# A change to a kernel

A Trainium2 kernel in raw Bass. Each change is traced through the code before it is run; then its result is given, and at the end why.

## The inputs

The reference program's inputs, by name, type and shape:

~~~text
L0_attn_query: float32 [2, 1024, 128]
L0_attn_Wq: float32 [128, 128]
L0_attn_Wk: float32 [128, 128]
L0_attn_Wv: float32 [128, 128]
L0_attn_Wo: float32 [128, 128]
L0_attn_lambda_q1: float32 [4]
L0_attn_lambda_k1: float32 [4]
L0_attn_lambda_q2: float32 [4]
L0_attn_lambda_k2: float32 [4]
L0_attn_subln_w: float32 [8]
L0_ffn_W1: float32 [512, 128]
L0_ffn_b1: float32 [512]
L0_ffn_W2: float32 [128, 512]
L0_ffn_b2: float32 [128]
L0_ffn_scale: float32 []
L0_c: float32 [2, 128]
L0_wmod: float32 [128, 768]
L1_attn_wq_w: float32 [128, 128]
L1_attn_wq_b: float32 [128]
L1_attn_wk_w: float32 [128, 128]
L1_attn_wk_b: float32 [128]
L1_attn_wv_w: float32 [128, 128]
L1_attn_wv_b: float32 [128]
L1_attn_wo_w: float32 [128, 128]
L1_attn_wo_b: float32 [128]
L1_ffn_W_r: float32 [128, 128]
L1_ffn_W_k: float32 [128, 128]
L1_ffn_W_v: float32 [128, 128]
L1_ffn_mu_r: float32 [128]
L1_ffn_mu_k: float32 [128]
L1_c: float32 [2, 128]
L1_wmod: float32 [128, 768]
L2_attn_w_kv_down: float32 [128, 128]
L2_attn_w_kv_up: float32 [128, 2048]
L2_attn_w_q: float32 [128, 1024]
L2_attn_w_out: float32 [1024, 128]
L2_ffn_router_w: float32 [64, 128]
L2_ffn_e_bias: float32 [64]
L2_ffn_gate_w: float32 [64, 128, 64]
L2_ffn_up_w: float32 [64, 128, 64]
L2_ffn_down_w: float32 [64, 64, 128]
L2_ffn_sh_gate_w: float32 [128, 256]
L2_ffn_sh_up_w: float32 [128, 256]
L2_ffn_sh_down_w: float32 [256, 128]
L2_c: float32 [2, 128]
L2_wmod: float32 [128, 768]
L3_attn_Wq: float32 [128, 128]
L3_attn_Wk: float32 [128, 128]
L3_attn_Wv: float32 [128, 128]
L3_attn_Wo: float32 [128, 128]
L3_attn_norm_const: float32 [1, 16, 1, 1]
L3_ffn_W1: float32 [512, 128]
L3_ffn_b1: float32 [512]
L3_ffn_W2: float32 [128, 512]
L3_ffn_b2: float32 [128]
L3_ffn_scale: float32 []
L3_c: float32 [2, 128]
L3_wmod: float32 [128, 768]
~~~

## The kernel

This version passes the check below. Parts that the changes do not touch are left out, as marked.

~~~python
import math
import numpy as np
import concourse.bass as bass
from concourse import mybir
from contextlib import ExitStack
F32 = mybir.dt.float32
BF16 = mybir.dt.bfloat16
ALU = mybir.AluOpType
ACT = mybir.ActivationFunctionType
X_AXIS = mybir.AxisListType.X
C = 128
B = 2
T = 1024
N = B * T
CW = 512
# ... lines 16 to 25 left out
E = 64
# ... lines 27 to 29 left out
PH = 64
HALF = T // 2
class Programs:
    def __init__(self, sp=None, pool=None, pe=None, act=None, dve=None):
        self.sp, self.pool, self.pe, self.act, self.dve = sp, pool, pe, act, dve
# ... lines 35 to 61 left out
class NormSems:
    def __init__(self, nc):
        sem = lambda n: nc.alloc_semaphore("norm_" + n)
# ... lines 65 to 68 left out
class SetupSems:
    def __init__(self, nc):
        sem = lambda n: nc.alloc_semaphore("setup_" + n)
        self.ones_done, self.cast_loaded, self.centre_done = sem("ones_done"), sem("cast_loaded"), sem("centre_done")
        self.ident_loaded, self.x_loaded = sem("ident_loaded"), [sem("x%d_loaded" % i) for i in range(3)]
class Residents:
    def __init__(self, nc):
        sb = lambda n, s, d=F32: nc.alloc_sbuf_tensor(n + "_res", s, d)
# ... lines 77 to 82 left out
        self.identb = sb("identb", [128, 128], BF16)
# ... lines 84 to 91 left out
        self.ps = nc.alloc_psum_tensor("ps", [128, 8, CW], F32)
        self.norm_sems, self.setup_sems = NormSems(nc), SetupSems(nc)
class Weights:
    def __init__(self, nc, ctx, name):
        self.nc, self.ctx, self.name, self.loads = nc, ctx, name, []
        self.loaded = nc.alloc_semaphore(name + "weights_loaded")
# ... lines 98 to 104 left out
    @property
    def count(self):
        return 16 * len(self.loads)
class Attn:
    def __init__(self, nc, name, rows, dim, groups, heads_of_group, mask):
# ... lines 110 to 122 stand in the diff
def chunk(c):
    return c // 2, slice((c % 2) * CW, (c % 2) * CW + CW)
class Modulation:
    PARTS = (slice(0, 1), slice(1, 2), slice(2, LAYERS))
    def __init__(self, nc, ctx):
        sb = lambda n, s: ctx.enter_context(nc.sbuf_tensor("mod_" + n, s, F32))
# ... lines 129 to 132 left out
        sems = lambda n, count: [nc.alloc_semaphore(f"mod_{n}{part}") for part in range(count)]
        self.loaded, self.products, self.step = sems("loaded", 2), sems("products", 2), sems("step", 2)
        self.silu_done, self.cT_loaded = nc.alloc_semaphore("mod_silu"), nc.alloc_semaphore("mod_cT_loaded")
        self.n_loads = [0, 0]
        self.STEPS = 7
def modulation_programs(R, M, part, bank=0):
    layers = M.PARTS[part]
    n = layers.stop - layers.start
    PRODUCTS = n * 6
    late = min(part, 1)
    loaded, silu_done, products, step = M.loaded[late], M.silu_done, M.products[late], M.step[late]
    turn = max(part - 1, 0)
    base = M.STEPS * turn
    mod, gate = R.mod[:, layers], R.gate[:, layers.start * 2 * B:layers.stop * 2 * B]
    made = R.ps[:, bank, 0:n * 6 * B].rearrange("p (l k b) -> p l k b", l=n, k=6)
    def on_pe(pe, share=0, shares=1):
        lo, hi = PRODUCTS * share // shares, PRODUCTS * (share + 1) // shares
        if share == 0:
            pe.wait_ge(loaded, 16 * M.n_loads[late])
            pe.wait_ge(silu_done, 1)
        for i in range(lo, hi):
            l, k = i // 6, i % 6
            last = pe.matmul(R.ps[:, bank, i * B:(i + 1) * B], M.w[:, layers.start + l, k * C:(k + 1) * C],
                             M.sil[:, layers.start + l, :], start=True, stop=True)
        if hi == PRODUCTS:
            last.then_inc(products, 1)
    def copy_act(act):
        act.wait_ge(products, turn + 1)
        act.activation(mod, made, ACT.Copy).then_inc(step, 1)
    def copy_dve(dve):
        dve.wait_ge(products, turn + 1)
# ... lines 164 to 179 left out
def setup_stage(nc, R, M, dram, W):
# ... lines 181 to 188 left out
    M.n_loads = [1, len(late_loads)]
    def on_sp(sp):
        for sem, dst, src in loads:
            sp.dma_start(dst, src).then_inc(sem, 16)
    def late_sp(sp):
        for sem, dst, src in late_loads:
            sp.dma_start(dst, src).then_inc(sem, 16)
    def on_pool(pool):
# ... lines 197 to 200 left out
        pool.dma_start(R.identb[:], dram["ident"]).then_inc(S.cast_loaded, 16)
# ... lines 202 to 211 left out
    return Programs(sp=on_sp, pool=on_pool, act=on_act, dve=on_dve), Programs(sp=late_sp)
# ... lines 213 to 215 left out
class Norm:
    def __init__(self, R, layer, half, W, ready, load_table=True, pool_program=None, chunks=NC):
        S = R.norm_sems
        self.R, self.layer, self.half, self.W, self.ready = R, layer, half, W, ready
# ... lines 220 to 222 left out
        S.rows = self.n0
    def centre(self, pe, c):
        R, S = self.R, self.R.norm_sems
# ... lines 226 to 229 left out
        R, S = self.R, self.R.norm_sems
        pe.wait_ge(S.squared, self.n0 + c + 1)
        pe.matmul(R.ps[:, c, :], R.ones[:], R.sq[:, c, :], start=True, stop=True).then_inc(S.var, 1)
    def apply(self, dve, c):
        R, S = self.R, self.R.norm_sems
        b, t = chunk(c)
        shift, scale1, _g = mod_cols(R, self.layer, self.half, b)
# ... lines 237 to 245 left out
        R, S = self.R, self.R.norm_sems
# ... lines 247 to 249 left out
        R, S = self.R, self.R.norm_sems
# ... lines 251 to 263 left out
        return Programs(sp=self.on_sp, pool=self.pool_program, act=self.on_act)
# ... lines 265 to 296 left out
def h_block(R, tb):
    b, s = tb // 8, tb % 8
# ... lines 299 to 302 left out
def load_rows(A, idx, slot, operand, queue, parts=range(3), loaded=None):
    rows = 4 * A.dim // A.row_tiles
    dst = (A.q, A.k)[operand]
    b, first = idx // (A.groups // B), idx % (A.groups // B) * 4 * A.dim
    for part in parts:
        for i in range(6):
            if PART_OF[operand][i] == part:
                for rt in range(A.row_tiles):
                    f = first + rt * rows
                    queue.dma_start(dst[1 + i:122 + i:8, slot, rt, :], A.parts[f:f + rows, operand, part, b, :])\
                         .then_inc(loaded or A.ld[slot], 16)
def load_mask(A, idx, slot, queue):
# ... lines 315 to 322 stand in the diff
def init_operands(A, stage):
    two_ones = float(np.array([0x3F803F80], np.uint32).view(np.float32)[0])
    def program(pool):
        two = slice(2 * stage, 2 * stage + 2)
# ... lines 327 to 357 left out
def project_stage(nc, R, ctx, W, A, layer, join, modulation, last_chunk=None):
    pre = f"pj{layer}"
    bias = A.mask
    sb = lambda n, s, d=F32: ctx.enter_context(nc.sbuf_tensor(pre + n, s, d))
# ... lines 362 to 364 left out
    A.mrow = sb("mrow", [1, B, T], BF16)
    sem = lambda n: nc.alloc_semaphore(pre + n)
    scaled, qk, part1, rested, part2, part3, vp = (
        sem(n) for n in ("scaled", "qk", "part1", "rested", "part2", "part3", "vp"))
# ... lines 369 to 373 left out
    VALUES = (0, 1, 6, 7)
    A.cleared = [(v_done[0], 8), (S.logged, n0 + NC) if last_chunk else (rested, 4)]
    A.v_done, A.modulation, A.split, A.mask_set = v_done, modulation, (third, 4), mask_set
    A.first_split = (part3, 4)
    A.projected, full = (part1, 2 * NC), R.rstd
    def part_waits(queue, part, o):
        queue.wait_ge((part1, part2, part3)[part], 3 + o)
    def on_sp(sp):
        sp.wait_ge(A.inited[0], A.n_inited[0])
        for part in range(2):
            part_waits(sp, part, 0)
            load_rows(A, 0, 0, 0, sp, (part,))
            if bias and part == 0:
                sp.wait_ge(mask_set, 1)
                load_mask(A, 0, 0, sp)
    def on_pool(pool):
        pool.wait_ge(A.inited[0], A.n_inited[0])
        part_waits(pool, 0, 1)
        load_rows(A, 0, 0, 1, pool, (0,), A.pool_ld)
        part_waits(pool, 2, 0)
        load_rows(A, 0, 0, 0, pool, (2,), A.pool_ld)
# ... lines 395 to 397 left out
    def second_parts(pool):
        for n in range(4, 9):
            if n < 8:
# ... lines 401 to 403 left out
                pool.tensor_tensor(full[:, n - 4, :], full[:, n - 4, :], parts[:, o, 0, b, t], ALU.subtract).then_inc(taken, 1)
            if n > 4:
# ... lines 406 to 408 left out
                pool.tensor_tensor(parts[:, o, 2, b, t], full[:, n - 5, :], parts[:, o, 1, b, t], ALU.subtract).then_inc(third, 1)
    A.second_parts = second_parts
    def on_pe(pe):
        def values(c, blocks=range(4)):
# ... lines 413 to 415 left out
            for i in blocks:
                last = pe.matmul(R.ps[:, VALUES[c], i * C:(i + 1) * C], h_block(R, 4 * c + i), w[:, 2, :],
                                 start=True, stop=True)
            if blocks[-1] == 3:
                last.then_inc(vp, 1)
# ... lines 421 to 426 left out
        def second_batch(c, o, halves=range(2)):
# ... lines 428 to 430 left out
            for half in halves:
                t = slice(half * (CW // 2), (half + 1) * (CW // 2))
                last = pe.matmul(R.ps[:, 4 + o, t], w[:, o, :], h_chunk(R, c)[:, t], start=True, stop=True)
            if halves[-1] == 1:
                last.then_inc(qk, 1)
# ... lines 436 to 446 left out
        A.among_maxima = {4: lambda: second_batch(3, 0, range(0, 1)), 5: lambda: second_batch(3, 0, range(1, 2)),
                          6: lambda: second_batch(3, 1, range(0, 1)), 7: lambda: second_batch(3, 1, range(1, 2))}
        slots = [*range(8, 14)] if last_chunk else [*range(4), *range(8, 16)]
        def share(i):
            if i == 0:
                pe.wait_ge(v_done[1], 4)
            modulation[0](pe, i, len(slots))
        for i, slot in enumerate(slots):
# ... lines 455 to 466 left out
    def on_act(act):
# ... lines 468 to 497 left out
        for part in (1, 2):
            part_waits(act, part, 1)
            load_rows(A, 0, 0, 1, act, (part,))
# ... lines 501 to 520 left out
    join.prepare = scale_weights
    def on_dve(dve):
# ... lines 523 to 535 left out
        for n in range(5):
            if n < 4:
# ... lines 538 to 540 left out
                if bias:
                    dve.scalar_tensor_tensor(rest[:, n, :], R.ps[:, n, :], bqk[:, n % 2:n % 2 + 1], first,
                                             ALU.add, ALU.subtract).then_inc(rested, 1)
                else:
                    dve.tensor_tensor(rest[:, n, :], R.ps[:, n, :], first, ALU.subtract).then_inc(rested, 1)
            if n:
# ... lines 547 to 549 left out
                dve.tensor_tensor(parts[:, m % 2, 2, b, t], rest[:, m, :], parts[:, m % 2, 1, b, t],
                                  ALU.subtract).then_inc(part3, 1)
# ... lines 552 to 563 left out
        if layer == 1:
            decay_programs(R, W)[1](dve)
    return Programs(sp=on_sp, pool=on_pool, pe=on_pe, act=on_act, dve=on_dve)
def softmax_stage(nc, R, ctx, W, A):
    pre, RT, ROWS, D, NG = A.name, A.row_tiles, A.rows, A.dim, A.groups
# ... lines 569 to 578 stand in the diff
    rec = R.xc
    packed = sb("packed", [128, 2, 32])
# ... lines 581 to 591 stand in the diff
                                            for w in ("den_out", "den_packed", "rec_out", "rec_in")]
    logged, inverted, divided, last_rec = (sem(n) for n in ("logged", "inverted", "divided", "last_rec"))
    gathered = [sem("gathered%d" % i) for i in range(2)]
    combined, map_squared = sem("combined"), sem("map_squared")
    A.map_squared = map_squared
    den_dram, rec_dram = (nc.dram_tensor(pre + n, [2, 8, CW], F32, kind="Internal").ap() for n in ("den", "rec"))
    def place(u):
        return u // 4, (u % 4) // 2, u % 2, (u // 4 % 2) * 2 + u % 2
    def rows_of(j):
        r = head_row(A, j)
        return slice(r, r + ROWS), (ROWS * j) // 128
# ... lines 603 to 618 stand in the diff
    def quotient(n):
        return A.on[:, n % 2, :] if A.maps else A.on[:, n // 2, n % 2 * CW:n % 2 * CW + CW]
    def dve_bank(*what):
        return 2 * (turn_no[what] % 2)
    A.divided, A.last_bank = (divided, 2 * PAIRS), dve_bank("spread")
    def filled(*what):
        return 2 * turn_no[what] + 2
    def emptied(*what):
# ... lines 627 to 634 stand in the diff
        sp.wait_ge(A.inited[1], A.n_inited[1])
        for g in (2, 3):
            load_group(A, g, g, sp)
# ... lines 638 to 643 stand in the diff
            sp.dma_start(den_dram[c], o[8::16, c, :]).then_inc(den_out[c], 16)
            sp.wait_ge(den_out[c], times)
# ... lines 646 to 657 stand in the diff
                    load_mask(A, 2 * kk - 1, (kk - 1) % 2 * 2 + 1, sp)
            if A.maps:
                b, pair = n // 2 // (PAIRS // B), n // 2 % (PAIRS // B)
                sp.wait_ge(divided, n + 1)
                for g in range(2):
# ... lines 663 to 674 stand in the diff
            if g >= 2:
                pool.wait_ge(pv_done, 8 * ((g // 2 - 1) * 4 + 2 + g % 2 + 1))
            slot = g % 2
# ... lines 678 to 696 stand in the diff
                pool.wait_ge(gathered[n % 2], 128 * (n // 2))
            pool.tensor_tensor(quotient(n), o[:, n % 2, :], rec[:, n % 2, :], ALU.mult).then_inc(divided, 1)
        stage_v(0)
        A.second_parts(pool)
        split(0)
        stage_v(1)
        for u in range(UNITS - 1):
            kk, chunk_i, g, _s = place(u)
            if chunk_i == 1 and g == 1 and kk + 1 < PAIRS:
                stage_v(2 * (kk + 1))
            if chunk_i == 0 and g == 0 and kk:
# ... lines 708 to 715 left out
    def on_pe(pe):
        def wait_bank(*what):
            if turn_no[what] >= 2:
                pe.wait_ge(bank_free, turn_no[what] - 1)
            return dve_bank(*what)
        def p1_slot(u, i):
            kk, chunk_i, g, slot = place(u)
# ... lines 723 to 729 stand in the diff
            t0 = chunk_i * CW + tb * 128
            for d in (1, 0):
# ... lines 732 to 753 stand in the diff
            if half == 0:
                if s == 0 and g == 0 and u:
                    pe.wait_ge(pv_out, u // 2)
                if s == 0 and chunk_i == 0:
                    pe.wait_ge(v_ready, kk * 2 + g + 1)
                pe.wait_ge(exp_done, u * 32 + (4 * s + 4))
            for j in range(4):
                last = pe.matmul(R.ps[32 * j:32 * j + 32, 6, cols], vst[:, g, s, j * HG // 4, :],
                                 p[:, s % 2, j, cols], start=(g == 0 and s == 0 and half == 0),
                                 stop=(g == 1 and s == 7 and half == 1))
            if half:
                last.then_inc(pv_done, 1)
        def spread():
            pe.wait_ge(pv_out, 2 * PAIRS)
            pe.matmul(R.ps[:, wait_bank("spread"), :], den_spread[:], o[:, 1, :], start=True, stop=True).then_inc(bank_full, 2)
        pe.wait_ge(W.loaded, W.count)
        for i in range(16):
            if i < 2:
                pe.wait_ge(*A.cleared[i])
# ... lines 773 to 788 stand in the diff
                score(u, s, 0)
                if slots[0]:
                    p1_slot(*slots[0])
                score(u, s, 1)
                if before[0] >= 0:
                    pv(*before, 0)
                score(u, s, 2)
                if slots[1]:
                    p1_slot(*slots[1])
# ... lines 798 to 805 stand in the diff
        A.last_products, A.last_spread = last_products, spread
    def on_act(act):
        def take(kk, c):
            act.wait_ge(pv_done, 8 * (4 * kk + 2 * c + 2))
# ... lines 810 to 818 left out
        for u in range(UNITS):
            for s in range(8):
                if u * 8 + s >= 2:
                    act.wait_ge(pv_done, u * 8 + s - 1)
                for e in range(4):
                    n = u * 32 + 4 * s + e
                    act.wait_ge(p2_full, n + 1)
                    act.activation(p[:, s % 2, e, :], R.ps[:, score_bank(n), :], ACT.Exp).then_inc(exp_done, 1)
# ... lines 827 to 832 left out
        def last_reciprocal():
            act.wait_ge(bank_full, filled("spread"))
            act.wait_ge(divided, 2 * PAIRS - 2)
            act.activation(rec[:, 1, :], R.ps[:, dve_bank("spread"), :], ACT.Ln).then_inc(last_rec, 1)
            act.wait_ge(last_rec, 1)
            act.activation(rec[:, 1, :], rec[:, 1, :], ACT.Exp, scale=-1.0).then_inc(last_rec, 1)
        A.last_take, A.last_reciprocal = lambda: take(PAIRS - 1, 1), last_reciprocal
    def on_dve(dve):
        def reduce(u, i):
# ... lines 842 to 860 stand in the diff
            if A.maps:
                dve.wait_ge(gathered[1], 128 * (PAIRS - 1))
# ... lines 863 to 885 stand in the diff
            for c, rows in COMBINED:
                b, t = chunk(c)
                halves = (b + 1) * (PAIRS // B) - (c == 3)
                dve.wait_ge(gathered[c % 2], 128 * halves)
                dve.scalar_tensor_tensor(R.rstd[rows, c, :], A.maps[rows, 1, b, t], W.cols[rows, 4:5], A.maps[rows, 0, b, t],
                                         ALU.mult, ALU.add).then_inc(combined, 1)
        A.last_divide = divide_last
    return Programs(sp=on_sp, pool=on_pool, pe=on_pe, act=on_act, dve=on_dve)
def lambda_programs(W):
# ... lines 895 to 898 left out
    def dots_dve(dve):
# ... lines 900 to 902 left out
        dve.tensor_reduce(dots[:], prod[:], X_AXIS, ALU.add).then_inc(step, 1)
    def on_dve(dve):
        dve.wait_ge(exped, 1)
        dve.tensor_tensor(cols[:, 3:4], dots[:, 1:2], dots[:, 0:1], ALU.subtract).then_inc(step, 1)
        dve.wait_ge(step, 3)
        dve.tensor_scalar(cols[:, 4:5], cols[:, 3:4], LAMBDA_INIT, None, ALU.subtract).then_inc(step, 1)
# ... lines 909 to 916 left out
def diff_out_stage(nc, R, ctx, W, A, join):
    sb = lambda n, s, d=F32: ctx.enter_context(nc.sbuf_tensor("do_" + n, s, d))
    sem = lambda n: nc.alloc_semaphore("do_" + n)
# ... lines 920 to 922 left out
    picked, copied, squared, ms, deviated, inverted, spread, normed, proj, done = (
        sem(n) for n in ("picked", "copied", "squared", "ms", "dev", "inverted", "spread", "normed", "proj", "done"))
    A.finished, join.ready = (done, NC), [(done, c + 1) for c in range(NC)]
    early, late = slice(0, 96), slice(96, 128)
    PICKED, MS = A.last_bank, (2 - A.last_bank, 7)
    SPREAD = (1, 3, 2 - A.last_bank, 1)
    def on_pe(pe):
# ... lines 930 to 936 left out
        for c in range(3):
            last = pe.matmul(R.ps[32 * c:32 * c + 32, MS[0], :], W.head_sum[:], sq[:, c, :], start=True, stop=True)
        last.then_inc(ms, 1)
# ... lines 940 to 978 left out
    def on_dve(dve):
# ... lines 980 to 983 left out
        def result(c):
            b, t = chunk(c)
            dve.wait_ge(proj, c + 1)
            dve.scalar_tensor_tensor(R.x[:, b, t], R.ps[:, 4 + c, :], mod_cols(R, 0, 0, b)[2], R.x[:, b, t],
                                     ALU.mult, ALU.add).then_inc(done, 1)
# ... lines 989 to 1002 left out
def value_out_stage(nc, R, ctx, W, A, join):
    lift = ctx.enter_context(nc.sbuf_tensor("o1lift", [C, B], F32))
    proj, lifted, done = (nc.alloc_semaphore("o1" + n) for n in ("proj", "lifted", "done"))
    join.ready = [(done, c + 1) for c in range(NC)]
    BANK, PARTS = (1, 3, 6, 7), A.groups // 2 // B
    def on_pe(pe):
        def output(c):
            b, t = chunk(c)
            pe.wait_ge(A.divided[0], 2 * PARTS * (b + 1) - 1 + c % 2)
            for i in range(PARTS):
                last = pe.matmul(R.ps[:, BANK[c], :], W.wo[:, i, :], A.on[:, b * PARTS + i, t], start=(i == 0),
                                 stop=(i == PARTS - 1))
            last.then_inc(proj, 1)
# ... lines 1016 to 1032 left out
    def on_dve(dve):
        def result(c):
# ... lines 1035 to 1037 left out
            dve.scalar_tensor_tensor(R.x[:, b, t], R.ps[:, BANK[c], :], mod_cols(R, 1, 0, b)[2], R.x[:, b, t], ALU.mult, ALU.add)\
               .then_inc(done, 1)
# ... lines 1040 to 1051 left out
def out_stage(nc, R, ctx, W, layer, half, name, rhs, parts, w, ready, join):
    proj, done = (nc.alloc_semaphore(name + n) for n in ("proj", "done"))
    join.ready = [(done, c + 1) for c in range(NC)]
    def on_pe(pe):
        pe.wait_ge(W.loaded, W.count)
        for c in range(NC):
            pe.wait_ge(*ready(c))
            for i in range(parts):
                last = pe.matmul(R.ps[:, c, :], w[:, i, :], rhs(i, c), start=(i == 0), stop=(i == parts - 1))
# ... lines 1061 to 1063 left out
            last.then_inc(proj, 1)
# ... lines 1065 to 1072 left out
    def on_dve(dve):
        for c in range(NC):
# ... lines 1075 to 1077 left out
            dve.scalar_tensor_tensor(R.x[:, b, t], R.ps[:, c, :], gate, R.x[:, b, t], ALU.mult, ALU.add).then_inc(done, 1)
# ... lines 1079 to 1081 left out
def lora_stage(nc, R, ctx, W, layer, rows, join):
    pre = f"ff{layer}"
    sb = lambda n, s, d=F32: ctx.enter_context(nc.sbuf_tensor(pre + n, s, d))
    sem = lambda n: nc.alloc_semaphore(pre + n)
# ... lines 1086 to 1092 left out
    turned, copied, spread, outer, eff, up, act_done, down, lifted, done = (
        sem(n) for n in ("turned", "copied", "spread", "outer", "eff", "up", "act", "down", "lifted", "done"))
    if join:
        join.ready = [(done, c + 1) for c in range(NC)]
    W.rows_done, W.eff = done, eff
    S, n0 = R.norm_sems, rows.n0
    def on_pe(pe):
        def turn(b):
            pe.wait_ge(S.out, n0 + 2 * b + 1)
            for i in range(2):
                lt = R.h[:, b, 5 + i:5 + i + 15:2]
                last = pe.transpose(R.ps[0:8, 4 + 2 * b, i * C:(i + 1) * C], lt, R.ident[:])
            last.then_inc(turned, 1)
# ... lines 1106 to 1123 left out
        def downs(c):
            pe.wait_ge(act_done, (c + 1) * HB)
            for hb in range(HB):
                last = pe.matmul(R.ps[:, 4 + c, :], w2e[:, c // 2, hb, :], hid[:, c % 2, hb, :],
                                 start=(hb == 0), stop=(hb == HB - 1))
            last.then_inc(down, 1)
        turn(0)
# ... lines 1131 to 1134 left out
        turn(1)
# ... lines 1136 to 1170 left out
    def on_dve(dve):
# ... lines 1172 to 1203 left out
        for c in range(NC):
# ... lines 1205 to 1207 left out
            dve.scalar_tensor_tensor(R.x[:, b, t], R.ps[:, 4 + c, :], mod_cols(R, layer, 1, b)[2], R.x[:, b, t],
                                     ALU.mult, ALU.add).then_inc(done, 1)
# ... lines 1210 to 1215 left out
def mix_stage(nc, R, ctx, W, rows, join):
    sb = lambda n, s, d=F32: ctx.enter_context(nc.sbuf_tensor("mx_" + n, s, d))
    sem = lambda n: nc.alloc_semaphore("mx_" + n)
# ... lines 1219 to 1224 left out
    inv, part, mix, prod, sig, relu, sqd, vprod, step, done = (
        sem(n) for n in ("inv", "part", "mix", "prod", "sig", "relu", "sqd", "vprod", "step", "done"))
    join.ready = [(done, c + 1) for c in range(NC)]
# ... lines 1228 to 1254 left out
    def on_dve(dve):
# ... lines 1256 to 1258 left out
        for c in range(NC):
# ... lines 1260 to 1264 left out
            for i in range(2):
                dve.tensor_scalar(own[:, i, c, :], h_chunk(R, c), mu[:, i:i + 1], None, ALU.mult).then_inc(part, 1)
                dve.wait_ge(part, 2 * c + i + 1)
# ... lines 1268 to 1272 left out
        for c in range(NC):
# ... lines 1274 to 1279 left out
            dve.tensor_tensor(R.x[:, b, t], R.x[:, b, t], k[:, c, :], ALU.add).then_inc(done, 1)
# ... lines 1281 to 1283 left out
def latent_stage(nc, R, W, lat):
    w = W.down
    prod, done = (nc.alloc_semaphore("lt_" + n) for n in ("prod", "done"))
# ... lines 1287 to 1292 left out
    def on_act(act):
        for c in range(NC):
            b, t = chunk(c)
            act.wait_ge(prod, c + 1)
            act.activation(lat[:, b, t], R.ps[:, c, :], ACT.Copy).then_inc(done, 1)
    return Programs(pe=on_pe, act=on_act)
def causal_stage(nc, R, ctx, W, dram, lat, y):
    pre = "ca"
    sb = lambda n, s, d=F32: ctx.enter_context(nc.sbuf_tensor(pre + n, s, d))
    sem = lambda n: nc.alloc_semaphore(pre + n)
# ... lines 1303 to 1309 left out
    nm = sb("nm", [128, 4])
# ... lines 1311 to 1316 left out
    s_full, max_done, exp_done = sem("s_full"), sem("max_done"), sem("exp_done")
# ... lines 1318 to 1323 left out
    HALVES = (slice(0, PH), slice(PH, 2 * PH))
    PER_STEP = 8
    PER_BATCH = PER_STEP // B
    PAIRS = STEPS * PER_STEP
    def place(n):
        return n // PER_STEP, n % PER_STEP // PER_BATCH, n % PER_BATCH
    def row_tile(n, long):
        return 7 - place(n)[2] if long else place(n)[2]
    def ends_batch(n):
        return n % PER_BATCH == PER_BATCH - 1
    def turns(n, heads, long):
        return [("turn", n, long, heads, half) for half in range(2)]
    def short_turns(n):
        return turns(n, (0, 1), 0)
    def long_turns(n, hh):
        return turns(n, (hh,), 1)
# ... lines 1340 to 1384 left out
    def on_pe(pe):
# ... lines 1386 to 1394 left out
        def project(hp, m):
            if m == 0 and hp >= 2:
                pe.wait_ge(w_loaded[hp % 2], 48 * (hp // 2))
            bank = open_bank(("project", hp, m))
            if m < 8:
                b, t = chunk(m % 4)
                for cols in HALVES:
                    last = pe.matmul(R.ps[cols, bank, :], w[:, hp % 2, m // 4, cols], h_chunk(R, m) if m < 4 else lat[:, b, t],
                                     start=True, stop=True)
                last.then_inc(t_full, 1)
                return
            b, t = chunk(m - 8)
            for i in range(4):
                for cols in HALVES:
                    first = t.start + i * 128 + cols.start
                    last = pe.matmul(R.ps[cols, bank, i * C:(i + 1) * C], lat[:, b, first:first + PH],
                                     w[:, hp % 2, 2, :], start=True, stop=True)
            last.then_inc(t_full, 1)
        def score_part(n, long, c, bank, cols):
            hp, b, j = place(n)
            tb = row_tile(n, long)
            for hh in range(2):
                rows = HALVES[hh]
                last = pe.matmul(R.ps[:, 2 * hh + bank, 0:cols], q[rows, hp % 2, b, tb * 128:(tb + 1) * 128],
                                 k[rows, hp % 2, b, c * CW:c * CW + cols], start=True, stop=True)
                if not long or c:
                    last.then_inc(s_full, 1)
# ... lines 1422 to 1434 left out
        def turn(pair):
            _t, n, long, heads, _half = pair[0]
            banks = [open_bank(what) for what in pair]
            pe.wait_ge(exp_done, scores_of(n, long) + heads[-1] + 1)
            blocks = [(hh, s) for hh in heads for s in range(row_tile(n, long) + 1)]
            for i, (hh, s) in enumerate(blocks):
                for bank, rows in zip(banks, HALVES):
                    last = pe.transpose(R.ps[:, bank, i * PH:(i + 1) * PH], probabilities(n, long)[rows, hh, s * 128:(s + 1) * 128],
                                        R.ident[rows, rows])
                    if i + 1 == len(blocks):
                        last.then_inc(t_full, 1)
        def product(n, long):
            hp, b, j = place(n)
            tb = row_tile(n, long)
# ... lines 1449 to 1453 left out
            for s in range(tb + 1):
                for hh in range(2):
                    last = pe.matmul(R.ps[PH * hh:PH * hh + PH, 6 + tb // 4, (tb % 4) * 128:(tb % 4 + 1) * 128],
                                     v[:, hp % 2, b, s, PH * hh:PH * hh + PH], pT[long][:, hh, s, :],
                                     start=(s == 0), stop=(s == tb))
            last.then_inc(pv_done, 1)
# ... lines 1460 to 1462 left out
        for n in range(-1, PAIRS):
            if n + 2 < PAIRS:
                short_score(n + 2)
            if n >= 0:
                turn(long_turns(n, 0))
            if n + 1 < PAIRS:
                long_score_first(n + 1)
            if n >= 0:
                turn(long_turns(n, 1))
            if n + 1 < PAIRS:
                long_score_rest(n + 1)
                turn(short_turns(n + 1))
# ... lines 1475 to 1492 left out
    def on_act(act):
        def move(what):
            bank = bank_of(what)
            act.wait_ge(t_full, number[what] + 1)
            if what[0] == "project":
                dst, scale = projected(*what[1:])
                act.activation(dst, R.ps[:, bank, :], ACT.Copy, scale=scale).then_inc(t_a, 1)
            else:
                act.activation(*turned(what, R.ps[:, bank, :]), ACT.Copy).then_inc(t_a, 1)
        def exponential(n, long, hh):
            _h, b, _j = place(n)
            tb = row_tile(n, long)
            a = scores_of(n, long) + hh
            act.wait_ge(max_done, a + 1)
            row = probabilities(n, long)[:, hh, 0:(tb + 1) * 128]
            act.activation(row, row, ACT.Exp, bias=nm[:, a % 4:a % 4 + 1], scale=-1.0, accum_out=rs[:, b, tb, hh:hh + 1]).then_inc(exp_done, 1)
        def take_short(n):
            hp, b, _j = place(n)
# ... lines 1511 to 1533 left out
    def on_dve(dve):
        def move(what):
            bank = bank_of(what)
            dve.wait_ge(t_full, number[what] + 1)
            if what[0] == "project":
                dst, scale = projected(*what[1:])
                dve.tensor_scalar(dst, R.ps[:, bank, :], scale, None, ALU.mult).then_inc(t_d, 1)
            else:
                dve.tensor_copy(*turned(what, R.ps[:, bank, :])).then_inc(t_d, 1)
        def maximum(n, long, hh):
            tb = row_tile(n, long)
            a = scores_of(n, long) + hh
            dve.wait_ge(s_full, a + 1)
            if a >= 4:
                dve.wait_ge(exp_done, a - 3)
            cols = (tb + 1) * 128
# ... lines 1550 to 1553 left out
            dve.tensor_tensor_reduce(probabilities(n, long)[:, hh, 0:cols], src, late[:, T - cols:T], -1.0, LARGEST,
                                     ALU.add, ALU.min, nm[:, a % 4:a % 4 + 1]).then_inc(max_done, 1)
        def invert(n):
            b = place(n)[1]
            dve.wait_ge(exp_done, scores_of(n, 1) + 2)
# ... lines 1559 to 1563 left out
        def take_long(n):
            hp, b, _j = place(n)
# ... lines 1566 to 1593 left out
    def on_pool(pool):
        pool.memset(late[:, 0:T - 128], 0.0).then_inc(W.late_loaded, 1)
        for n in range(PER_BATCH - 1, PAIRS, PER_BATCH):
            hp, b, _j = place(n)
# ... lines 1598 to 1602 left out
    return Programs(sp=on_sp, pool=on_pool, pe=on_pe, act=on_act, dve=on_dve)
def moe_stage(nc, R, ctx, W, dram, rows, join):
    sb = lambda n, s, d=F32: ctx.enter_context(nc.sbuf_tensor("ex_" + n, s, d))
    sem = lambda n: nc.alloc_semaphore("ex_" + n)
# ... lines 1607 to 1609 left out
    rw, bias, before, shw = W.rw, W.bias, W.before, W.shw
# ... lines 1611 to 1624 left out
        sem(n) for n in ("prod", "scored", "step", "top", "weighed", "turned", "out_a", "out_d"))
# ... lines 1626 to 1635 left out
    ld = [sem("ld0"), sem("ld1")]
# ... lines 1637 to 1639 left out
        sem(n) for n in ("g_full", "silu", "u_full", "su", "hid", "d", "res"))
    G_BANK, U_BANK = 4, 5
    STEPS = EP // 2
    join.ready = [(res_done, c + 1) for c in range(NC)]
    def on_sp(sp):
        def load(pair, slot):
            sp.dma_start(wg[:, slot, :], dram["ex_gate"][bass.ds(pair * C, C), :]).then_inc(ld[slot], 16)
            sp.dma_start(wu[:, slot, :], dram["ex_up"][bass.ds(pair * C, C), :]).then_inc(ld[slot], 16)
            sp.dma_start(wd[:, slot, :], dram["ex_down"][bass.ds(pair * C, C), :]).then_inc(ld[slot], 16)
        def load_routed(pair, slot):
            for e in range(2):
                sp.dma_start(wb[e * EH:(e + 1) * EH, slot, :],
                             w_dram[bass.ds(pair * 2 + e, 1), :].broadcast_to([EH, N])).then_inc(w_ld[slot], 16)
# ... lines 1653 to 1679 left out
    def on_pe(pe):
        pe.wait_ge(W.loaded, W.count)
        for tb in range(TB):
            if tb % 4 == 0:
                pe.wait_ge(S.out, n0 + tb // 4 + 1)
            last = pe.matmul(R.ps[:, tb // 8, (tb % 8) * E:(tb % 8 + 1) * E], h_block(R, tb), rw[:],
                             start=True, stop=True)
        last.then_inc(prod, 1)
# ... lines 1688 to 1704 left out
        for h in range(2):
            pe.wait_ge(weighed, h + 1)
            for i in range(4):
                last = pe.transpose(R.ps[:, 6 + h, i * 128:(i + 1) * 128],
                                    paired[:, 4 * h + i].rearrange("p b e -> p (b e)"), R.ident[:])
            last.then_inc(turned, 1)
# ... lines 1711 to 1720 left out
        def step(kk, first=False):
            for i in range(8):
                m = kk * 8 + i
                slot, c = i // 4, i % 4
                if c == 0:
                    pe.wait_ge(ld[slot], kk * 48 + 48)
# ... lines 1727 to 1764 left out
        def step(kk, first=False):
# ... lines 1766 to 1774 left out
    def on_dve(dve):
# ... lines 1776 to 1794 left out
        for wd in (2, 1):
            a, b = slice(0, wd), slice(wd, 2 * wd)
# ... lines 1797 to 1808 left out
        tt(g4(gt), other, own, ALU.subtract)
# ... lines 1810 to 1815 left out
        after(dve.tensor_reduce(rank[:], g4(gt), X_AXIS, ALU.add))
        dve.wait_ge(routed, n)
        ts(limit[:], rank[:], 3.5, -4e37, ALU.subtract, ALU.mult)
# ... lines 1819 to 1823 left out
        for tb in range(TB):
            dve.max(top[:, tb, :], masked[:, tb, :]).then_inc(top_step, 1)
        for tb in range(TB):
            dve.wait_ge(top_step, tb + 1)
            dve.match_replace(left[:, tb, :], top[:, tb, :], masked[:, tb, :], -2e38).then_inc(top_step, 1)
# ... lines 1829 to 1843 left out
        def step(kk, first=False):
# ... lines 1845 to 1872 left out
    return Programs(sp=on_sp, pool=on_pool, pe=on_pe, act=on_act, dve=on_dve)
def linear_stage(nc, R, ctx, W, attn):
    sb = lambda n, s, d=F32: ctx.enter_context(nc.sbuf_tensor("la_" + n, s, d))
    sem = lambda n: nc.alloc_semaphore("la_" + n)
# ... lines 1877 to 1884 left out
    kvp, v_copied, k_copied, k_squared, k_sum, k_floor, k_root, k_inverted, k_hat, outer, masked, att, done = (
        sem(n) for n in ("kvp", "v_copied", "k_copied", "k_squared", "k_sum", "k_floor", "k_root", "k_inverted", "k_hat", "outer",
                         "masked", "att", "done"))
# ... lines 1888 to 1894 left out
    def on_pe(pe):
        def project(c):
# ... lines 1897 to 1903 left out
            for a in range(2):
                for i in range(4):
                    last = pe.matmul(R.ps[:, 2 * (c % 2) + a, i * C:(i + 1) * C], h_block(R, 4 * c + i), wkv[:, a, :],
                                     start=True, stop=True)
            last.then_inc(kvp, 1)
        def mean_square(c):
# ... lines 1910 to 1912 left out
            last = pe.matmul(R.ps[32 * c:32 * c + 32, 4, :], W.head_sum[:], q2[:, c, :], start=True, stop=True)
            if c == NC - 1:
                last.then_inc(q_norm, 1)
        def outers(b):
            pe.wait_ge(q_copied, b + 2)
            for g in (2 * b, 2 * b + 1):
                pe.wait_ge(k_hat, g + 1)
                for i in range(4):
                    last = pe.matmul(R.ps[:, 5 + b, 0:C], k[:, 4 * g + i, :], v[:, 4 * g + i, :],
# ... lines 1922 to 2029 left out
    return Programs(sp=on_sp)
def build_program(nc, dram, out):
    R = Residents(nc)
# ... lines 2033 to 2069 left out
        A.v = tile(ctx, A.name + "v", [128, A.groups, 8, A.heads_of_group, 9])
        A.q = tile(ctx, A.name + "q", [128, 4, A.row_tiles, T], BF16)
        A.k = tile(ctx, A.name + "k", [128, 4, A.row_tiles, T], BF16)
    def softmax_results(ctx, A):
        A.parts = tile(ctx, A.name + "parts_sb", [C, 2, 3, B, T], BF16)
        A.on = tile(ctx, A.name + "on", [128, 2, CW] if not A.mask else [128, A.groups // 2, T])
        A.maps = tile(ctx, A.name + "maps", [128, 2, B, T]) if not A.mask else None
# ... lines 2077 to 2084 left out
    def first_half():
        kept = ExitStack()
        M = Modulation(nc, kept)
# ... lines 2088 to 2135 left out
        W.before = W.add("before", [128, GRP * GRP], dram["before"].broadcast_to([128, GRP * GRP]))
# ... lines 2137 to 2180 left out
    for pair in range(4):
# ... lines 2182 to 2244 left out
~~~

## The check

Each version is built for the chip and then run in the instruction-level simulator with its race detector on. The run must end, and the outputs must be finite and agree with the reference within bounds. A version can fail by a data race, a semaphore race, a deadlock, NaN or inf, wrong values, a read of memory that it has not written, or a refusal by the build. The simulator fills memory that was never written with NaN and refuses most reads of bytes that still belong to an earlier tile.

## Change 1, to the kernel above

~~~diff
--- before.py
+++ after.py
@@ -110,13 +110,15 @@
         self.name, self.rows, self.dim, self.groups = name, rows, dim, groups
         self.row_tiles = 4 * rows // 128
         self.heads_of_group, self.mask = heads_of_group, mask
-        self.spare = (7, 15, 23)
+        self.spare_step = rows // 4
+        self.spare_rows = slice(7, 128, self.spare_step)
         self.scale = dim ** -0.5
         self.n_scaled = 2 if mask else 1
         self.ld = [nc.alloc_semaphore(f"{name}ld{i}") for i in range(4)]
         self.pool_ld = nc.alloc_semaphore(name + "pool_ld")
         self.n_loads = 12 * self.row_tiles + (2 if mask else 0)
         self.n_pool_loads = 4 * self.row_tiles
+        self.zero_rows = None
         self.inited = [nc.alloc_semaphore(name + "inited0"), nc.alloc_semaphore(name + "inited1")]
         n = 2 + (2 if mask else 0)
         self.n_inited = [n + 1, n]
@@ -315,8 +317,12 @@
     for r in (0, 64):
         queue.dma_start(A.k[r:r + 1, slot, :, :], A.mrow[:, idx // (A.groups // B), :].unsqueeze(1).broadcast_to([1, A.row_tiles, T]))\
              .then_inc(A.ld[slot], 16)
+def load_queries(A, idx, slot, queue):
+    load_rows(A, idx, slot, 0, queue)
+    if idx >= 4:
+        queue.dma_start(A.q[A.spare_rows, slot, :, :], A.zero_rows[:]).then_inc(A.ld[slot], 16)
 def load_group(A, idx, slot, queue):
-    load_rows(A, idx, slot, 0, queue)
+    load_queries(A, idx, slot, queue)
     load_rows(A, idx, slot, 1, queue)
     if A.mask:
         load_mask(A, idx, slot, queue)
@@ -569,10 +575,10 @@
     HG = A.heads_of_group
     UNITS = 2 * NG
     PAIRS = NG // 2
+    LEAD = 7
     sb = lambda n, s, d=F32: ctx.enter_context(nc.sbuf_tensor(pre + n, s, d))
     sem = lambda n: nc.alloc_semaphore(pre + n)
     q, k, ld = A.q, A.k, A.ld
-    qm = sb("qm", [128, 2, RT, CW], BF16)
     vst = sb("vst", [128, 2, 8, HG, 32])
     p = sb("p", [128, 2, 4, CW])
     o = sb("o", [128, 2, CW])
@@ -581,11 +587,13 @@
     nm = sb("nm", [128, 2, 4, 4, 2])
     m0 = sb("m0", [128, 4, 4])
     m1 = sb("m1", [128, 4, 4])
-    m2 = sb("m2", [128, 4, 4])
-    mt = sb("mt", [128, 4, 4, ROWS], BF16)
+    mt = sb("mt", [128, 4, 4, 4], BF16)
+    mr = sb("mr", [128, 2, 2, 32], BF16)
+    A.zero_rows = sb("zero_rows", [512 // ROWS, RT, T], BF16)
     zero = sb("zero", [128, 8, 9])
     den_spread = W.den_spread
-    bank_full, bank_free, max_ready, mt_ready = sem("bank_full"), sem("bank_free"), sem("max_ready"), sem("mt_ready")
+    bank_full, bank_free = sem("bank_full"), sem("bank_free")
+    mt_step, rows_in = sem("mt_step"), sem("rows_in")
     p2_full, exp_done, pv_done, pv_out = sem("p2_full"), sem("exp_done"), sem("pv_done"), sem("pv_out")
     v_ready, pool_step = sem("v_ready"), sem("pool_step")
     den_out, den_packed, rec_out, rec_in = [[sem("%s%d" % (w, i)) for i in range(2)]
@@ -603,16 +611,11 @@
     def slot_of(i):
         return i // 4, i // 2 % 2, i % 2
     def ahead(u, s):
-        slots = [(u + 1 + n // 16, n % 16) for n in (6 + 2 * s, 7 + 2 * s)]
+        slots = [(u + 1 + n // 16, n % 16) for n in (LEAD + 2 * s, LEAD + 1 + 2 * s)]
         return [x if x[0] < UNITS else None for x in slots]
     def turns_at(u, s):
         return s == 6 and u + 1 < UNITS
-    turns = [("max", 0, i) for i in range(16)] + [("max", 1, i) for i in range(4)] + [("turn", 0)]
-    turns += [("max", 1, i) for i in range(4, 6)]
-    for u in range(UNITS):
-        for s in range(8):
-            turns += [("max", *x) for x in ahead(u, s) if x]
-            turns += [("turn", u + 1)] if turns_at(u, s) else []
+    turns = [("max", u, i) for u in range(UNITS) for i in range(16)]
     turns += [("spread",)]
     turn_no = {what: n for n, what in enumerate(turns)}
     COMBINED = [(0, slice(0, 128)), (1, slice(0, 128)), (3, slice(0, 96)), (2, slice(0, 128))]
@@ -627,8 +630,6 @@
         return turn_no[what] + 1
     def score_bank(n):
         return (4, 5, 7)[n % 3]
-    def bf16_bank(b):
-        return R.ps[:, b, :].bitcast(BF16).rearrange("p (r t) -> p r t", r=2)[:, 0:RT, :]
     def on_sp(sp):
         sp.wait_ge(*A.first_split)
         load_group(A, 1, 1, sp)
@@ -638,6 +639,16 @@
         sp.wait_ge(*A.split)
         if A.mask:
             sp.wait_ge(A.mask_set, B)
+        def maxima_rows(u):
+            _k, chunk_i, _g, slot = place(u)
+            sp.wait_ge(mt_step, 3 * u + 3)
+            for i in range(4):
+                for pair in range(2):
+                    rows = slice(7 + 64 * pair, 64 + 64 * pair, 8) if RT == 1 else A.spare_rows
+                    to = q[rows, slot, pair % RT, chunk_i * CW:chunk_i * CW + CW].rearrange("p (t i r) -> p t i r", t=4, i=4)
+                    sp.dma_start(to[:, :, i, :], mr[32 * i:32 * i + 32, u % 2, pair, :]).then_inc(rows_in, 16)
+        for u in range(3):
+            maxima_rows(u)
         for n in range(2 * PAIRS - 1):
             kk, c, times = n // 2 + 2, n % 2, 16 * (n // 2 + 1)
             sp.wait_ge(pv_out, n + 1)
@@ -646,12 +657,13 @@
             sp.dma_start(packed[:, c, :], den_dram[c].rearrange("r (a t) -> (r a) t", a=16)).then_inc(den_packed[c], 16)
             sp.wait_ge(inverted, n + 1)
             sp.dma_start(rec_dram[c].rearrange("r (a t) -> (r a) t", a=16), packed[:, c, :]).then_inc(rec_out[c], 16)
+            maxima_rows(2 * n + 3)
             sp.wait_ge(rec_out[c], times)
             sp.dma_start(rec[:, c, :], rec_dram[c].unsqueeze(1).broadcast_to([8, 16, CW])).then_inc(rec_in[c], 16)
             if c and kk < PAIRS:
                 sp.wait_ge(exp_done, (kk - 1) * 128)
                 load_group(A, 2 * kk, kk % 2 * 2, sp)
-                load_rows(A, 2 * kk + 1, kk % 2 * 2 + 1, 0, sp)
+                load_queries(A, 2 * kk + 1, kk % 2 * 2 + 1, sp)
             if n >= 2 and not c and kk - 1 < PAIRS:
                 load_rows(A, 2 * kk - 1, (kk - 1) % 2 * 2 + 1, 1, sp)
                 if A.mask:
@@ -663,12 +675,15 @@
                     for j in range(4):
                         r, ch = 32 * j + 16 * g, 32 * pair + 16 * g + 8 * (j // 2)
                         sp.dma_start(A.maps[ch:ch + 8, j % 2, b, c * CW:c * CW + CW], A.on[r:r + 8, c, :]).then_inc(gathered[c], 16)
+            if 2 * n + 4 < UNITS:
+                maxima_rows(2 * n + 4)
     def on_pool(pool):
         pool.wait_ge(A.inited[1], A.n_inited[1])
         pool.memset(vst[:], 0.0).then_inc(pool_step, 1)
         pool.memset(mt[:], 0.0).then_inc(pool_step, 1)
         pool.memset(zero[:], 0.0).then_inc(pool_step, 1)
-        pool.wait_ge(pool_step, 3)
+        pool.memset(A.zero_rows[:], 0.0).then_inc(pool_step, 1)
+        pool.wait_ge(pool_step, 4)
         def stage_v(g):
             if g % (NG // B) == 0:
                 pool.wait_ge(A.v_done[g // (NG // B)], 8)
@@ -678,19 +693,14 @@
             pool.tensor_tensor(vst[:, slot, :, :, 16 * slot:16 * slot + 9], A.v[:, g],
                                zero[:].unsqueeze(2).broadcast_to([128, 8, HG, 9]), ALU.add).then_inc(v_ready, 1)
         def split(u):
-            pool.wait_ge(max_ready, u + 1)
-            if u:
-                pool.wait_ge(bank_full, filled("turn", u - 1))
-            none, done = zero[:, 0:4, 0:4], 3 + u * 4
-            pool.tensor_tensor(mt[:, :, :, A.spare[0]], m0[:], none, ALU.add).then_inc(pool_step, 1)
+            part, none, done = mt[:].rearrange("p h k t -> p k h t"), zero[:, 0:4, 0:4], 4 + u * 3
+            pool.wait_ge(mt_step, 3 * u + 1)
+            pool.tensor_tensor(part[:, 0], m0[:], none, ALU.add).then_inc(pool_step, 1)
             pool.wait_ge(pool_step, done + 1)
-            pool.tensor_tensor(m1[:], m0[:], mt[:, :, :, A.spare[0]], ALU.subtract).then_inc(pool_step, 1)
-            pool.wait_ge(pool_step, done + 2)
-            pool.tensor_tensor(mt[:, :, :, A.spare[1]], m1[:], none, ALU.add).then_inc(pool_step, 1)
+            pool.tensor_tensor(m1[:], m0[:], part[:, 0], ALU.subtract).then_inc(pool_step, 1)
+            pool.tensor_tensor(part[:, 1], m0[:], part[:, 0], ALU.subtract).then_inc(pool_step, 1)
             pool.wait_ge(pool_step, done + 3)
-            pool.tensor_tensor(m2[:], m1[:], mt[:, :, :, A.spare[1]], ALU.subtract).then_inc(pool_step, 1)
-            pool.wait_ge(pool_step, done + 4)
-            pool.tensor_tensor(mt[:, :, :, A.spare[2]], m2[:], none, ALU.add).then_inc(mt_ready, 1)
+            pool.tensor_tensor(part[:, 2], m1[:], part[:, 1], ALU.subtract).then_inc(mt_step, 1)
         def divide(n):
             pool.wait_ge(rec_in[n % 2], 16 * (n // 2 + 1))
             if A.maps and n >= 2:
@@ -723,7 +733,7 @@
             tb, hf, z = slot_of(i)
             if i == 0 and chunk_i == 0:
                 by_pool = 0 if slot else A.n_pool_loads
-                pe.wait_ge(ld[slot], 16 * ((kk // 2 + 1) * A.n_loads - by_pool))
+                pe.wait_ge(ld[slot], 16 * ((kk // 2 + 1) * A.n_loads + kk // 2 - by_pool))
                 if u == 0:
                     pe.wait_ge(A.pool_ld, 16 * A.n_pool_loads)
             bank = wait_bank("max", u, i)
@@ -732,22 +742,13 @@
                 rows, rt = rows_of(2 - 2 * z + d)
                 pe.matmul(R.ps[:, bank + d, :], q[rows, slot, rt, t0:t0 + 128],
                           k[rows, slot, rt, hf * CW:(hf + 1) * CW], start=True, stop=True).then_inc(bank_full, 1)
-        def turn(u):
-            pe.wait_ge(mt_ready, u + 1)
-            out = bf16_bank(wait_bank("turn", u))
-            for tb in range(4):
-                for r in range(RT):
-                    last = pe.transpose(out[:, r, tb * 128:(tb + 1) * 128],
-                                        mt[:].rearrange("p b h w -> p b (h w)")[:, tb, r * 128:(r + 1) * 128],
-                                        R.identb[:])
-            last.then_inc(bank_full, 2)
         def score(u, s, e):
             rows, rt = rows_of(e)
             n = u * 32 + 4 * s + e
             if n >= 3:
                 pe.wait_ge(exp_done, n - 2)
             pe.matmul(R.ps[:, score_bank(n), :], k[rows, place(u)[3], rt, s * 128:(s + 1) * 128],
-                      qm[rows, u % 2, rt, :], start=True, stop=True).then_inc(p2_full, 1)
+                      q[rows, place(u)[3], rt, place(u)[1] * CW:(place(u)[1] + 1) * CW], start=True, stop=True).then_inc(p2_full, 1)
         def pv(u, s, half):
             kk, chunk_i, g, _s = place(u)
             cols = slice(half * 256, half * 256 + 256)
@@ -773,16 +774,13 @@
             p1_slot(0, i)
             if i in A.among_maxima:
                 A.among_maxima[i]()
-        for i in range(4):
-            p1_slot(1, i)
-        turn(0)
-        for i in range(4, 6):
+        for i in range(LEAD):
             p1_slot(1, i)
         pe.wait_ge(*A.projected)
         pe.wait_ge(A.v_done[1], 8)
         pe.wait_ge(*A.modulation[3][0])
         for u in range(UNITS):
-            pe.wait_ge(bank_free, emptied("turn", u))
+            pe.wait_ge(rows_in, 128 * (u + 1))
             for s in range(8):
                 slots = ahead(u, s)
                 before = (u, s - 1) if s else (u - 1, 7)
@@ -798,8 +796,6 @@
                 score(u, s, 3)
                 if before[0] >= 0:
                     pv(*before, 1)
-                if turns_at(u, s):
-                    turn(u + 1)
         def last_products():
             for half in range(2):
                 pv(UNITS - 1, 7, half)
@@ -842,19 +838,16 @@
             tb, hf, z = slot_of(i)
             dve.wait_ge(bank_full, filled("max", u, i))
             bank = dve_bank("max", u, i)
-            dve.tensor_reduce(nm[:, u % 2, tb, 2 - 2 * z:4 - 2 * z, hf], R.ps[:, bank:bank + 2, :],
+            dve.tensor_reduce(nm[:, u % 2, 2 - 2 * z:4 - 2 * z, tb, hf], R.ps[:, bank:bank + 2, :],
                               X_AXIS, ALU.max, negate=True).then_inc(bank_free, 1)
         def join(u):
             dve.wait_ge(bank_free, emptied("max", u, 15))
-            dve.tensor_reduce(m0[:], nm[:, u % 2], X_AXIS, ALU.min).then_inc(max_ready, 1)
-        def merge(u):
-            _k, chunk_i, _g, slot = place(u)
-            dve.wait_ge(bank_full, filled("turn", u))
+            dve.tensor_tensor(m0[:], nm[:, u % 2, :, :, 0], nm[:, u % 2, :, :, 1], ALU.min).then_inc(mt_step, 1)
+        def turn(u):
+            dve.wait_ge(mt_step, 3 * u + 2)
             if u >= 2:
-                dve.wait_ge(exp_done, u * 32 - 32)
-            t0 = chunk_i * CW
-            dve.tensor_tensor(qm[:, u % 2], q[:, slot, :, t0:t0 + CW], bf16_bank(dve_bank("turn", u)),
-                              ALU.add).then_inc(bank_free, 1)
+                dve.wait_ge(rows_in, 128 * (u - 1))
+            dve.transpose(mr[:, u % 2].rearrange("p a r -> p (a r)"), mt[:].rearrange("p h k t -> p (h k t)")).then_inc(mt_step, 1)
         def divide_last():
             dve.wait_ge(last_rec, 2)
             dve.wait_ge(divided, 2 * PAIRS - 1)
@@ -863,23 +856,24 @@
             dve.tensor_tensor(quotient(2 * PAIRS - 1), o[:, 1, :], rec[:, 1, :], ALU.mult).then_inc(divided, 1)
         for i in range(16):
             reduce(0, i)
+        reduce(1, 0)
         join(0)
-        for i in range(4):
+        for i in range(1, 3):
             reduce(1, i)
-        merge(0)
-        for i in range(4, 6):
+        turn(0)
+        for i in range(3, LEAD):
             reduce(1, i)
         for u in range(UNITS):
             for s in range(8):
                 slots = ahead(u, s)
                 if slots[0]:
                     reduce(*slots[0])
-                if s == 5 and u < UNITS - 1:
-                    join(u + 1)
+                if turns_at(u, s):
+                    turn(u + 1)
                 if slots[1]:
                     reduce(*slots[1])
-                if turns_at(u, s):
-                    merge(u + 1)
+                if s == 4 and u + 1 < UNITS:
+                    join(u + 1)
         if A.maps:
             A.modulation[2](dve)
             lambda_programs(W)[2](dve)
~~~

### Trace

1. The diff in order.
- `Attn`: `spare` goes; `spare_step = rows // 4`, `spare_rows` and `zero_rows` arrive.
- `load_queries`: for `idx >= 4` one extra DMA of zeros into `A.q[A.spare_rows, slot]`, adding 16 to `ld[slot]`.
- Softmax tensors: `qm`, `m2` go; `mt` shrinks to [128,4,4,4]; `mr`, `zero_rows` arrive; `max_ready`, `mt_ready` become `mt_step`, `rows_in`.
- `turns`: only max turns and spread. `LEAD = 7`.
- SP: `maxima_rows(u)`, 8 DMAs from `mr` into `q`.
- Pool: a fourth memset; `split` rewritten.
- PE: the `ld` count changes, `turn` goes, `score` reads `q`, and there is a wait on `rows_in`.
- DVE: `nm` layout, `join` by `tensor_tensor`, `turn` by 32x32 transpose, `merge` gone.

2. Index mapping. `mt` flattened has column 16h+4k+t. The Trainium skill's VectorE page says the DVE transposes each 32x32 block on its own. Thus column block a (0 or 1) holds heads 2a and 2a+1, and `mr[32i+16hh+4k+t, a, r]` = `mt[32i+r, 2a+hh, k, t]`, token 128t+32i+r. The destination `to[:, :, i, :]` is [8 rows, t=4, r=32] over columns 128t+32i+r. The source has 32 partitions in order (hh,k,t), so row p = 4hh+k.
- ROWS=32: rows 7+64a+8p give head 2a+hh at 64a+32hh+7+8k.
- ROWS=64: rows 7+16p in tile a give 64hh+7+16k.
The count is 8·4·32 = 1024 = 32·32. Both sides step partitions only in dim 0. The two shapes differ in rank, [8,4,32] against [32,32]; the element order agrees, and the Trainium skill states no rule that refuses this.

3. Do the new spare rows meet ones in `k`? `load_rows` writes rows 1+i step 8 for i = 0..5, so rows 7 modulo 8 are never loaded and hold what `init_operands` put there. Its body is left out; `two_ones`, a pair of bf16 ones, is printed. Row 7+8k is as before for 32-row heads. For 64-row heads 39 and 55 are new, and the filling lines are not printed. Part k=3 of `mt` stays at its memset zero, so that row adds nothing.

4. Who zeroes the spare rows before phase 1 reads them again? Slots 0..3 first take groups 0..3, with initialised operands. Group 4 goes into slot 0 at n=1, after `exp_done` 128, which follows all scores of units 0..3; these waited on `rows_in`, so the maxima DMAs had landed. The zero DMA covers 16 rows (ROWS=32) or 8, equal to `512 // ROWS`. The count at kk=2 is 2·n_loads+1, at kk=4 it is 3·n_loads+2: one zero DMA per reload, as `kk // 2` says. `zero_rows` is memset before `pool_step >= 4`, then split(0), then SP's `mt_step` 3, so the memset precedes its first DMA. Closed.

5. Does `maxima_rows(u)` overwrite `q` before phase 1 has read it? The wait `mt_step >= 3*u + 3` follows turn(u), split(u), join(u), and join waits for `bank_free` 16u+16, hence all 16 matmul pairs. Unit u+2 reads the same slot but the other 512 columns. Closed by the join's wait.

6. `mt_step`: join gives 3u+1, the last Pool op 3u+2, turn 3u+3. Turn(u) waits 3u+2, and DVE's order is join(0), turn(0), then join(1) at s=4 and turn(1) at s=6. Each increment follows the previous one, so no foreign increment meets a wait. m0 is rewritten by join(u+1) after turn(u), which waited for split(u)'s last read. `mt` is rewritten after `mt_step` 3u+4, which includes turn(u)'s read.

7. Pool counts: four memsets, then `done` = 4, 7, 10. In split(0), part 0 makes 5; m1 and part 1 both read it after 5 and make 7; the last op waits 7. It is m0-part0-part1 as before, with part 1 rounded to bf16 on write. Three increments per unit match `u * 3`.

8. Can `rows_in >= 128*(u+1)` be met by increments of `maxima_rows(u+1)`? `ahead(u, 4)` gives n=15 and 16: slots (u+1,15) and (u+2,0). PE issues (u+1,15) after its own wait for 128(u+1). Reduce, join, split, turn(u+1) and SP's next issue follow that. So a later set never flies beside an unfinished earlier one. The shared DMA semaphore that the skill's DMA page warns of is closed here. DVE's wait of 128(u-1) before rewriting `mr[:, u % 2]` covers the set of u-2.

9. Banks. `turn_no` of slot (u,i) is 16u+i; bank 0 or 2 alternates, and `bank_free` rises once per reduce. `filled` is 2·turn+2, two matmuls each. Spread has turn 16·UNITS, even, bank 0; the old 17·UNITS was even too, since UNITS is 2·NG. The reduce writes heads 2-2z and 3-2z at `[.., tb, hf]`, where d selects bank+d, as in `p1_slot`. Join reduces hf 0 against 1. `nm[:, u % 2]` is next written by reduce(u+2,0), after turn(u), which follows join(u).

10. Prologue: PE does 16 slots and then (1,0..6). DVE does reduce(1,0), join(0), reduces 1..2, turn(0), reduces 3..6. Turn(0) waits for Pool's split(0), and PE runs at most two turns ahead of DVE's reduces, so likely nothing circles. The loop starts at (1,7), matching LEAD.

11. SP order: units 0,1,2, then 2n+3 and 2n+4. The last n = 2·PAIRS-2 gives 4·PAIRS-1 = UNITS-1. At n=0, `pv_out` 1 comes in unit 2, whose rows were issued; `maxima_rows(3)` needs turn(3), at unit 2 s=6. At n=1, unit 5's rows come after unit 4 s=6, then group 4 is loaded; PE needs it at unit 6 s=4. At n=2, rows of unit 7 follow unit 6 s=6, then the keys of group 5 load; PE wants them at unit 7 s=4. No cycle there. Does `rec_in` now hang on a split behind a divide? Pool's divide(n) must stand after split(2n+3), and with maps before split(2n+5); lines 708 to 715 are left out. ACT's place for `inverted` is left out too.

12. Space shrinks: `qm` of RT·2048 bytes leaves and `zero_rows` of RT·2048 comes; `mt` and `m2` shrink by more than `mr`'s 256. The transpose takes bf16 [128,64], whole 32x32 blocks.

13. Forecast: every printed chain closes. The riskiest access is the in-place write of maxima into `q`, closed by `sp.wait_ge(mt_step, 3 * u + 3)` before and `pe.wait_ge(rows_in, 128 * (u + 1))` after. Residual doubt lies in the unprinted Pool and ACT order and the DMA's unequal shapes. A pass is expected.

Verdict before the run: it passes the check (chance of passing: 75 in 100).

### Result

The version passed the check.

## Why change 1 passed

A near version was refused by the build:

~~~text
AssertionError: tensor_tensor on nc.gpsimd: min with in0 dt.float32, in1 dt.float32 and out dt.float32 has no Pool-engine datapath: with a floating-point out the Pool engine runs only pow, or add, subtract and mult on floating-point inputs (neuron-cc: NCC_IBIR766 "the Pool engine only supports pow/add/subtract/mult for float TensorTensor", or NCC_IXCG966 / NCC_IXCG083 when in0 is a 32- or 64-bit integer); use nc.vector.tensor_tensor
  line 42, in run: @block.gpsimd
  line 46, in _: stage.pool(pool)
  line 714, in on_pool: split(0)
  line 700, in split: pool.tensor_tensor(m0[:], halves[:, :, :, 0], halves[:, :, :, 1], ALU.min).then_inc(pool_step, 1)
~~~

From that version to this one:

~~~diff
--- before.py
+++ after.py
@@ -642,5 +642,5 @@
         def maxima_rows(u):
             _k, chunk_i, _g, slot = place(u)
-            sp.wait_ge(mt_step, 2 * u + 2)
+            sp.wait_ge(mt_step, 3 * u + 3)
             for i in range(4):
                 for pair in range(2):
@@ -694,14 +694,11 @@
                                zero[:].unsqueeze(2).broadcast_to([128, 8, HG, 9]), ALU.add).then_inc(v_ready, 1)
         def split(u):
-            halves, part, done = nm[:, u % 2], mt[:].rearrange("p h k t -> p k h t"), 4 + u * 4
-            pool.wait_ge(bank_free, emptied("max", u, 15))
-            if u:
-                pool.wait_ge(mt_step, 2 * u)
-            pool.tensor_tensor(m0[:], halves[:, :, :, 0], halves[:, :, :, 1], ALU.min).then_inc(pool_step, 1)
-            pool.tensor_tensor(part[:, 0], halves[:, :, :, 0], halves[:, :, :, 1], ALU.min).then_inc(pool_step, 1)
-            pool.wait_ge(pool_step, done + 2)
+            part, none, done = mt[:].rearrange("p h k t -> p k h t"), zero[:, 0:4, 0:4], 4 + u * 3
+            pool.wait_ge(mt_step, 3 * u + 1)
+            pool.tensor_tensor(part[:, 0], m0[:], none, ALU.add).then_inc(pool_step, 1)
+            pool.wait_ge(pool_step, done + 1)
             pool.tensor_tensor(m1[:], m0[:], part[:, 0], ALU.subtract).then_inc(pool_step, 1)
             pool.tensor_tensor(part[:, 1], m0[:], part[:, 0], ALU.subtract).then_inc(pool_step, 1)
-            pool.wait_ge(pool_step, done + 4)
+            pool.wait_ge(pool_step, done + 3)
             pool.tensor_tensor(part[:, 2], m1[:], part[:, 1], ALU.subtract).then_inc(mt_step, 1)
         def divide(n):
@@ -844,6 +841,9 @@
             dve.tensor_reduce(nm[:, u % 2, 2 - 2 * z:4 - 2 * z, tb, hf], R.ps[:, bank:bank + 2, :],
                               X_AXIS, ALU.max, negate=True).then_inc(bank_free, 1)
+        def join(u):
+            dve.wait_ge(bank_free, emptied("max", u, 15))
+            dve.tensor_tensor(m0[:], nm[:, u % 2, :, :, 0], nm[:, u % 2, :, :, 1], ALU.min).then_inc(mt_step, 1)
         def turn(u):
-            dve.wait_ge(mt_step, 2 * u + 1)
+            dve.wait_ge(mt_step, 3 * u + 2)
             if u >= 2:
                 dve.wait_ge(rows_in, 128 * (u - 1))
@@ -857,8 +857,10 @@
         for i in range(16):
             reduce(0, i)
-        for i in range(2):
+        reduce(1, 0)
+        join(0)
+        for i in range(1, 3):
             reduce(1, i)
         turn(0)
-        for i in range(2, LEAD):
+        for i in range(3, LEAD):
             reduce(1, i)
         for u in range(UNITS):
@@ -871,4 +873,6 @@
                 if slots[1]:
                     reduce(*slots[1])
+                if s == 4 and u + 1 < UNITS:
+                    join(u + 1)
         if A.maps:
             A.modulation[2](dve)
~~~

The easiest place to break is the minimum over the two key halves of `nm`. The passing version takes it on the Vector engine: `dve.tensor_tensor(m0[:], nm[:, u % 2, :, :, 0], nm[:, u % 2, :, :, 1], ALU.min)`. `split` on Pool is left with `add` and `subtract` only. The near version ran that `ALU.min` on Pool, over float32 inputs and output, and the build stopped at `pool.tensor_tensor(m0[:], halves[:, :, :, 0], ...)`. The deciding rule comes from the message: in a `tensor_tensor` with a floating-point output, Pool runs only pow, or add, subtract and mult on floating-point inputs.

Moving the minimum makes a chain of three `mt_step` increments per unit: `join` gives 3u+1, the last op of `split` 3u+2, `turn` 3u+3. `split` and `turn` each wait for the one before, `join(u+1)` follows `turn(u)` in DVE's own order, and SP issues `maxima_rows` after `3 * u + 3`.

The other risk is writing maxima into `q` in place. `join` waits for `emptied("max", u, 15)`, so phase 1 has read those 512 columns before SP writes them; `pe.wait_ge(rows_in, 128 * (u + 1))` holds the scores until eight DMAs per unit have landed. The near version's run ended at the build, so it shows nothing about this ordering.

The trace in hindsight. The forecast was right. Steps 5, 6 and 8 decided it: the chain from the maxima through `mt_step` to `rows_in` closes, and its counts recompute (3 per unit, 128 per unit). No step's conclusion is false. In step 5, "Unit u+2 reads the same slot" holds only where `chunk_i` is 0; for the other units u+2 reads another slot, which is safe as well. Steps 6 and 7 followed the order and counts of the Pool ops without asking whether Pool may run each operation; they are `add` and `subtract`, which the message allows, and the `min` is on DVE. Steps 3 and 11 rested on left-out lines: the contents of the `k` rows, Pool's lines 708 to 715, and ACT's place for `inverted`. The pass settles these for the simulator, along with step 2's unequal DMA shapes; a chip run is not run.

To carry over. When a change moves an elementwise reduction step between engines, check that the engine has that operation for that instruction and dtype (a float `min` in `tensor_tensor` is refused on Pool), then recount the semaphore chain that the move makes.
